# A change to a kernel

A Trainium2 kernel in Tile for eight cores. Each change is traced through the code before it is run; then its result is given, and at the end why.

## The inputs

From the reference program:

~~~python
kernel_name = 'mk_hybrid_d1_jaxref_r8_1b6fe1'
~~~

The reference program's inputs, by name, type and shape, before any split over the cores:

~~~text
L0_attn_a_hidden_states: bfloat16 [8, 256, 256]
L0_attn_a_q_a_w: bfloat16 [192, 256]
L0_attn_a_q_a_ln_w: bfloat16 [192]
L0_attn_a_q_a_ln_b: bfloat16 [192]
L0_attn_a_q_b_w: bfloat16 [2048, 192]
L0_attn_a_q_rope_w: bfloat16 [1024, 192]
L0_attn_a_kv_a_w: bfloat16 [128, 256]
L0_attn_a_kv_a_ln_w: bfloat16 [64]
L0_attn_a_kv_a_ln_b: bfloat16 [64]
L0_attn_a_kv_b_w: bfloat16 [4096, 64]
L0_attn_a_o_w: bfloat16 [256, 2048]
L0_attn_b_W_in: bfloat16 [1024, 256]
L0_attn_b_conv_w: bfloat16 [512, 512]
L0_attn_b_W_x: bfloat16 [160, 512]
L0_attn_b_W_dt: bfloat16 [512, 128]
L0_attn_b_b_dt: bfloat16 [512]
L0_attn_b_D: bfloat16 [512]
L0_attn_b_W_out: bfloat16 [256, 512]
L0_ffn_gate_cp: bfloat16 [2033]
L0_ffn_up_cp: bfloat16 [2033]
L0_ffn_down_cp: bfloat16 [2033]
~~~

## The kernel

This version passes the check below.

~~~python
import math
import ml_dtypes
import numpy as np
import concourse.bass as bass
from concourse import mybir
from concourse.masks import make_identity
F32 = mybir.dt.float32
BF = mybir.dt.bfloat16
AF = mybir.ActivationFunctionType
ALU = mybir.AluOpType
NCORES = 8
NT = 8
N_CP = 2033
N_SAMPLES = 262144
EPS = 1e-5
SCALE = 1.0 / math.sqrt(192.0)
ALLAX = ("core_a", "core_b", "hbm")
def input_shard_spec():
    return {
        "L0_attn_a_hidden_states": (ALLAX, None, None),
        "L0_attn_a_q_b_w": (ALLAX, None),
        "L0_attn_a_q_rope_w": (ALLAX, None),
        "L0_attn_a_kv_b_w": (ALLAX, None),
        "L0_attn_a_o_w": (None, ALLAX),
        "L0_attn_b_W_in": (None, "hbm"),
        "L0_attn_b_conv_w": (("core_a", "core_b"), None),
        "L0_attn_b_D": (("core_a", "core_b"),),
        "L0_attn_b_W_out": (ALLAX, None),
    }
def _spline_table():
    t = np.linspace(0.0, N_CP - 1.0, N_SAMPLES, dtype=np.float64)
    i = np.clip(np.floor(t).astype(np.int64), 0, N_CP - 2)
    f = (t - i).astype(np.float32).astype(np.float64)
    f2, f3 = f * f, f * f * f
    w = [0.5 * (-f + 2 * f2 - f3), 0.5 * (2 - 5 * f2 + 3 * f3), 0.5 * (f + 4 * f2 - 3 * f3), 0.5 * (-f2 + f3)]
    n = np.arange(N_SAMPLES)
    row, col = n // 256, n % 256
    core, p = row // 128, row % 128
    beta = np.zeros((NCORES, 128, NT, 256), np.float64)
    for k in range(4):
        idx = np.clip(i + k - 1, 0, N_CP - 1)
        tap = idx - (254 * core + 2 * p - 3)
        assert tap.min() >= 0 and tap.max() < NT
        np.add.at(beta, (core, p, tap, col), w[k])
    return beta.reshape(NCORES * 128, NT * 256).astype(ml_dtypes.bfloat16)
def _rope_tables():
    inv = 1.0 / 10000.0 ** (np.arange(0, 64, 2, dtype=np.float32) / 64)
    fr = np.outer(np.arange(256, dtype=np.float32), inv)
    emb = np.concatenate([fr, fr], -1)
    cos, sin = np.cos(emb), np.sin(emb)
    sgn = np.concatenate([-np.ones(32), np.ones(32)])
    ssin = sin * sgn
    cq = np.concatenate([cos.T, cos.T], 0)
    sq = np.concatenate([ssin.T, ssin.T], 0)
    ck = np.concatenate([cos[:128], cos[128:]], 1)
    sk = np.concatenate([ssin[:128], ssin[128:]], 1)
    bf = ml_dtypes.bfloat16
    return np.concatenate([cq, sq], 1).astype(bf), np.concatenate([ck, sk], 1).astype(bf)
def _run(streams):
    live = list(streams)
    while live:
        live.sort(key=lambda st: st[0])
        dt = next(live[0][1], None)
        if dt is None:
            live.pop(0)
        else:
            live[0][0] += dt
def kernel(tc, ins, outs):
    nc = tc.nc
    I = {k.replace("L0_", ""): v for k, v in ins.items()}
    out = outs[0]
    V, S, G, T = nc.vector, nc.scalar, nc.gpsimd, nc.tensor
    ENG = mybir.EngineType
    beta_d = nc.inline_tensor(_spline_table(), name="beta_tab")
    rq_np, rk_np = _rope_tables()
    ropeq_d = nc.inline_tensor(rq_np, name="ropeq_tab")
    ropek_d = nc.inline_tensor(rk_np, name="ropek_tab")
    zero_d = nc.inline_tensor(np.zeros((4, 15), ml_dtypes.bfloat16), name="zero_tab")
    cpd = nc.dram_tensor("cp_pad", [3 * 2048 + 15], BF)
    with tc.sbuf_pool(name="wp", bufs=1) as W, tc.sbuf_pool(name="wk", bufs=2) as K, \
            tc.psum_pool(name="ps", bufs=1) as PS, tc.manual_schedule():
        def st(shape, dt, name):
            return W.tile(shape, dt, name=name)
        def bank(i, dt=F32):
            return PS.tile([128, 512] if dt == F32 else [128, 1024], dt, name="b%d" % i, tag="b%d" % i, bufs=1)
        rs_ = st([96, 2, 256], BF, "rs")
        ra = st([96, 8, 512], BF, "ra")
        qs = st([96, 2, 128], BF, "qs")
        qa = st([96, 8, 256], BF, "qa")
        vs = st([128, 256], BF, "vs")
        va = st([128, 8, 256], BF, "va")
        fs = st([128, 768], BF, "fs")
        fa = st([128, 8, 768], BF, "fa")
        bs = st([128, 384], BF, "bs")
        ba = st([128, 8, 384], BF, "ba")
        os_ = st([128, 2, 256], BF, "os")
        oa = [st([128, 8, 256], BF, "oa%d" % b) for b in range(2)]
        x = st([128, 2, 256], BF, "x")
        qbw = st([128, 2, 192], BF, "qbw")
        kvbw = st([128, 4, 64], BF, "kvbw")
        qrw = st([128, 192], BF, "qrw")
        qaw = st([96, 2, 256], BF, "qaw")
        kvaw = st([128, 256], BF, "kvaw")
        ropek = st([128, 256], BF, "ropek")
        ow = st([128, 2, 256], BF, "ow")
        qlw = st([96, 2], BF, "qlw")
        qlb = st([96, 2], BF, "qlb")
        klw = st([128, 1], BF, "klw")
        klb = st([128, 1], BF, "klb")
        cw = st([128, 3, NT], BF, "cw")
        beta = st([128, NT, 256], BF, "beta")
        wix = st([128, 4, 128], BF, "wix")
        wiz = st([128, 128], BF, "wiz")
        cvw = st([128, 512], BF, "cvw")
        wo = st([32, 512], BF, "wo")
        dvec = st([128, 1], BF, "dvec")
        ropeq = st([128, 512], BF, "ropeq")
        nc.sync.dma_start(out=x[:], in_=I["attn_a_hidden_states"][0].rearrange("(b p) h -> p b h", p=128))
        nc.sync.dma_start(out=qrw[:], in_=I["attn_a_q_rope_w"][:, :])
        nc.sync.dma_start(out=qbw[:], in_=I["attn_a_q_b_w"].rearrange("(h d) l -> d h l", d=128))
        nc.sync.dma_start(out=kvbw[:], in_=I["attn_a_kv_b_w"].rearrange("(h d) l -> d h l", d=128))
        nc.sync.dma_start(out=qaw[:], in_=I["attn_a_q_a_w"].rearrange("(c p) h -> p c h", p=96))
        nc.sync.dma_start(out=kvaw[:], in_=I["attn_a_kv_a_w"][:, :])
        nc.sync.dma_start(out=ow[:], in_=I["attn_a_o_w"].rearrange("(c p) d -> p c d", p=128))
        nc.sync.dma_start(out=ropek[:], in_=ropek_d[:, :])
        pid = nc.sync.partition_id()
        with nc.allow_non_contiguous_dma(reason="per-partition norm vectors"):
            nc.sync.dma_start(out=qlw[:], in_=I["attn_a_q_a_ln_w"].rearrange("(c p) -> p c", p=96))
            nc.sync.dma_start(out=qlb[:], in_=I["attn_a_q_a_ln_b"].rearrange("(c p) -> p c", p=96))
        ident = st([128, 128], BF, "ident")
        make_identity(nc, ident[:])
        for m, nm in enumerate(("ffn_gate_cp", "ffn_up_cp", "ffn_down_cp")):
            G.dma_start(out=cpd[15 + 2048 * m:15 + 2048 * m + N_CP].rearrange("(o n) -> o n", o=1), in_=I[nm].rearrange("(o n) -> o n", o=1))
        G.dma_start(out=bass.AP(cpd, 0, [[2048, 4], [1, 15]]), in_=zero_d[:, :])
        nc.sync.dma_start(out=cw[:], in_=bass.AP(cpd, pid * 254 + 12, [[2, 128], [2048, 3], [1, NT]]))
        nc.sync.dma_start(out=ropeq[:], in_=ropeq_d[:, :])
        nc.sync.dma_start(out=beta[:], in_=beta_d[bass.ds(pid * 128, 128), :].rearrange("p (j h) -> p j h", j=NT))
        nc.sync.dma_start(out=cvw[:], in_=I["attn_b_conv_w"][:, :])
        nc.sync.dma_start(out=wiz[:], in_=I["attn_b_W_in"][bass.ds((pid // 2) * 128 + 512, 128), :])
        nc.sync.dma_start(out=wix[:], in_=I["attn_b_W_in"][0:512, :].rearrange("(c p) h -> p c h", p=128))
        mhalf = st([128, 1], F32, "mhalf")
        V.memset(mhalf[:], -0.5)
        epst = st([128, 1], F32, "epst")
        V.memset(epst[:], EPS)
        ones = st([128, 1], F32, "ones")
        V.memset(ones[:], 1.0)
        kle = st([128, 4], F32, "kle")
        V.memset(kle[:, 0:1], 1.0)
        V.memset(kle[:, 1:2], 0.0)
        V.memset(kle[:, 2:3], 1.0)
        V.memset(kle[:, 3:4], 0.0)
        qlf = st([96, 4], F32, "qlf")
        warm = st([128, 1], F32, "warm")
        S.activation(warm[:], ones[:], AF.Sqrt, bias=epst[:])
        perm = st([128, 256], BF, "perm")
        for h in range(2):
            V.tensor_copy(perm[:, h * 64:h * 64 + 64], ident[:, (1 - h) * 64:(1 - h) * 64 + 64])
            for u in range(2):
                d0, s0 = 128 + h * 64 + u * 32, (1 - h) * 64 + (1 - u) * 32
                V.tensor_copy(perm[:, d0:d0 + 32], ident[:, s0:s0 + 32])
        def rstd_pow(mv):
            ve = K.tile([128, 1], F32, name="ve")
            V.tensor_scalar(ve[:], mv[:, 1:2], EPS, None, op0=ALU.add)
            rs = K.tile([128, 1], F32, name="rs")
            G.tensor_tensor(rs[:], ve[:], mhalf[:], op=ALU.pow)
            return rs
        def rstd_sqrt(mv, n):
            sd = K.tile([128, n], F32, name="sd%d" % n)
            S.activation(sd[:], mv[:, :, 1], AF.Sqrt, bias=epst[:])
            rs = K.tile([128, n], F32, name="rq%d" % n)
            V.reciprocal(rs[:], sd[:])
            return rs
        def stats(src, dst):
            s6 = K.tile([128, 6], F32, name="s6")
            V.bn_stats(s6[:], src)
            V.bn_aggr(dst, s6[:])
        with tc.collective(replica_groups=[list(range(NCORES))],
                           shared_outs=[qa[:], va[:], fa[:], ba[:], oa[0][:], oa[1][:], ra[:]], sems=7) as cc:
            def bcast(i, dst, src):
                inc = cc.remote_dma_broadcast_einops(dst, src, remote_sem=cc.sems[i], repeat="R p f -> S p R f")
                cc.wait_inc(cc.sems[i], inc, acquire=[dst])
            def busy(n):
                pz = bank(7)
                for _ in range(n):
                    T.matmul(pz[:], lhsT=ident[:], rhs=x[:].rearrange("p b h -> p (b h)"), start=True, stop=True)
            pr = bank(4, BF)
            for c in range(2):
                for k in range(2):
                    T.transpose(pr[0:96, c * 256 + k * 128:c * 256 + k * 128 + 128], qrw[:, c * 96:c * 96 + 96], perm[:, k * 128:k * 128 + 128])
            S.activation(rs_[:].rearrange("p c f -> p (c f)"), pr[0:96, 0:512], AF.Copy)
            bcast(6, ra[:], rs_[:].rearrange("p c f -> p (c f)"))
            mvx = st([128, 2, 2], F32, "mvx")
            rx = st([128, 2], F32, "rx")
            sx = st([128, 2], F32, "sx")
            for b in range(2):
                stats(x[:, b, :], mvx[:, b, :])
                S.activation(sx[:, b:b + 1], mvx[:, b, 1:2], AF.Sqrt, bias=epst[:])
            pa = bank(3)
            for c in range(2):
                for h in range(2):
                    T.matmul(pa[0:96, c * 128 + h * 64:c * 128 + h * 64 + 64], lhsT=qbw[:, h, c * 96:c * 96 + 96],
                             rhs=kvbw[:, 2 * h, :], start=True, stop=True)
            S.activation(qs[:].rearrange("p c f -> p (c f)"), pa[0:96, 0:256], AF.Copy)
            bcast(0, qa[:], qs[:].rearrange("p c f -> p (c f)"))
            G.dma_start(out=klw[0:64, :], in_=I["attn_a_kv_a_ln_w"].rearrange("(p o) -> p o", o=1))
            G.dma_start(out=klb[0:64, :], in_=I["attn_a_kv_a_ln_b"].rearrange("(p o) -> p o", o=1))
            G.dma_start(out=dvec[:], in_=I["attn_b_D"].rearrange("(p o) -> p o", o=1))
            G.dma_start(out=wo[:], in_=I["attn_b_W_out"][:, :])
            xn = st([128, 2, 256], BF, "xn")
            for b in range(2):
                V.reciprocal(rx[:, b:b + 1], sx[:, b:b + 1])
                V.tensor_scalar(xn[:, b, :], x[:, b, :], mvx[:, b, 0:1], rx[:, b:b + 1], op0=ALU.subtract, op1=ALU.mult)
            pw = bank(0, BF)
            wat = st([128, 2, 320], BF, "wat")
            for hb in range(2):
                for c in range(2):
                    T.transpose(pw[:, hb * 320 + c * 96:hb * 320 + c * 96 + 96], qaw[:, c, hb * 128:hb * 128 + 128], ident[0:96, 0:96])
                T.transpose(pw[:, hb * 320 + 192:hb * 320 + 320], kvaw[:, hb * 128:hb * 128 + 128], ident[:])
            S.activation(wat[:].rearrange("p a b -> p (a b)"), pw[:, 0:640], AF.Copy)
            xt = st([128, 2, 256], BF, "xt")
            for b in range(2):
                px = bank(5 + b, BF)
                for hb in range(2):
                    T.transpose(px[:, hb * 128:hb * 128 + 128], xn[:, b, hb * 128:hb * 128 + 128], ident[:])
                V.tensor_copy(xt[:, :, b * 128:b * 128 + 128], px[:, 0:256].rearrange("p (a s) -> p a s", a=2))
            qn = st([128, 2, 192], BF, "qn")
            kc = st([128, 2, 193], BF, "kc")
            V.memset(kc[:, :, 192:193], 1.0)
            V.tensor_copy(qlf[:, 0:2], qlw[:])
            V.tensor_copy(qlf[:, 2:4], qlb[:])
            mvq = st([128, 2, 2], F32, "mvq")
            mvk = st([128, 2, 2], F32, "mvk")
            plk = bank(2)
            plq = bank(1)
            plq1 = bank(4)
            for b in range(2):
                for hb in range(2):
                    T.matmul((plq, plq1)[b][:, 0:192], lhsT=xt[:, hb, b * 128:b * 128 + 128], rhs=wat[:, hb, 0:192], start=(hb == 0), stop=(hb == 1))
            for b in range(2):
                for hb in range(2):
                    T.matmul(plk[:, b * 128:b * 128 + 128], lhsT=xt[:, hb, b * 128:b * 128 + 128], rhs=wat[:, hb, 192:320], start=(hb == 0), stop=(hb == 1))
            pr2 = bank(3, BF)
            for h in range(2):
                for c in range(2):
                    T.transpose(pr2[:, h * 256 + c * 128:h * 256 + c * 128 + 128], ow[:, c, h * 128:h * 128 + 128], ident[:])
            busy(5)
            for b in range(2):
                stats((plq, plq1)[b][:, 0:192], mvq[:, b, :])
            sq = K.tile([128, 2], F32, name="sdq")
            S.activation(sq[:], mvq[:, :, 1], AF.Sqrt, bias=epst[:])
            for b in range(2):
                stats(plk[:, b * 128:b * 128 + 64], mvk[:, b, :])
            sk_ = K.tile([128, 2], F32, name="sdk")
            S.activation(sk_[:], mvk[:, :, 1], AF.Sqrt, bias=epst[:])
            rq = K.tile([128, 2], F32, name="rqq")
            V.reciprocal(rq[:], sq[:])
            nmq = K.tile([128, 1], F32, name="nmq")
            V.scalar_tensor_tensor(out=nmq[:], in0=mvq[:, 1, 0:1], scalar=-1.0, in1=rq[:, 1:2], op0=ALU.mult, op1=ALU.mult)
            S.activation(qn[:, 1, :], plq1[:, 0:192], AF.Identity, scale=rq[:, 1:2], bias=nmq[:])
            V.tensor_scalar(qn[:, 0, :], plq[:, 0:192], mvq[:, 0, 0:1], rq[:, 0:1], op0=ALU.subtract, op1=ALU.mult)
            pq = [bank(6, BF), bank(0, BF)]
            for b in (1, 0):
                for c in range(2):
                    T.transpose(pq[c][0:96, b * 128:b * 128 + 128], qn[:, b, c * 96:c * 96 + 96], ident[:])
            rk = K.tile([128, 2], F32, name="rqk")
            V.reciprocal(rk[:], sk_[:])
            nmk = K.tile([128, 2], F32, name="nmk")
            V.scalar_tensor_tensor(out=nmk[:], in0=mvk[:, :, 0], scalar=-1.0, in1=rk[:], op0=ALU.mult, op1=ALU.mult)
            for b in range(2):
                S.activation(kc[:, b, 128:192], plk[:, b * 128:b * 128 + 64], AF.Identity, scale=rk[:, b:b + 1], bias=nmk[:, b:b + 1])
            owt = st([128, 2, 256], BF, "owt")
            qt = st([96, 2, 256], BF, "qt")
            V.tensor_scalar(qt[:, 0, :], pq[0][0:96, 0:256], qlf[:, 0:1], qlf[:, 2:3], op0=ALU.mult, op1=ALU.add)
            S.activation(qt[:, 1, :], pq[1][0:96, 0:256], AF.Identity, scale=qlf[:, 1:2], bias=qlf[:, 3:4])
            S.activation(kc[:, :, 0:64], kc[:, :, 128:192], AF.Copy)
            busy(2)
            ck = ropek[:, 0:128].rearrange("p (b d) -> p b d", b=2)
            sk = ropek[:, 128:256].rearrange("p (b d) -> p b d", b=2)
            pkv = plk[:, 0:256].rearrange("p (b d) -> p b d", b=2)
            k1 = K.tile([128, 2, 64], BF, name="k1")
            k2 = K.tile([128, 2, 64], BF, name="k2")
            V.tensor_tensor(k1[:], pkv[:, :, 64:128], ck, op=ALU.mult)
            V.tensor_tensor(k2[:, :, 0:32], pkv[:, :, 96:128], sk[:, :, 0:32], op=ALU.mult)
            V.tensor_tensor(k2[:, :, 32:64], pkv[:, :, 64:96], sk[:, :, 32:64], op=ALU.mult)
            V.tensor_tensor(kc[:, :, 64:128], k1[:], k2[:], op=ALU.add)
            for e in range(2):
                h = slice(64 * e, 64 * e + 64)
                for i, v in enumerate((klw, klb)):
                    V.tensor_copy(kle[h, 2 * e + i:2 * e + i + 1], v[0:64, :])
            for v in (klw, klb):
                V.tensor_copy(v[64:128, :], v[0:64, :])
            dg = st([128, NT, 3, 128], BF, "dg")
            cwb = st([128, NT * 3], BF, "cwb")
            G.tensor_copy(cwb[:].rearrange("p (j m) -> p j m", m=3), cw[:].rearrange("p m j -> p j m"))
            G.affine_select(out=dg[:].rearrange("p j m r -> p (j m) r"),
                            in_=cwb[:].unsqueeze(2).to_broadcast([128, NT * 3, 128]),
                            compare_op=ALU.is_equal, fill=0.0, base=0, pattern=[[0, NT * 3], [-1, 128]], channel_multiplier=1)
            kt = st([128, 2, 256], BF, "kt")
            def keys_t():
                pk = [bank(6, BF), bank(5, BF)]
                for e in range(2):
                    for b in range(2):
                        T.transpose(pk[e][:, b * 128:b * 128 + 128], kc[:, b, e * 64:e * 64 + 128], ident[:])
                V.tensor_scalar(kt[:, 0, :], pk[0][:, 0:256], kle[:, 0:1], kle[:, 1:2], op0=ALU.mult, op1=ALU.add)
                S.activation(kt[:, 1, :], pk[1][:, 0:256], AF.Identity, scale=kle[:, 2:3], bias=kle[:, 3:4])
            def prep_v():
                S.activation(owt[:].rearrange("p a b -> p (a b)"), pr2[:, 0:512], AF.Copy)
                pv = bank(5)
                for h in range(2):
                    T.matmul(pv[h * 64:h * 64 + 64, 0:256], lhsT=kvbw[:, 2 * h + 1, :], rhs=owt[:, h, :], start=True, stop=True)
                S.activation(vs[:], pv[:, 0:256], AF.Copy)
                bcast(1, va[:], vs[:])
            def prep_b():
                cvd = st([128, 512], BF, "cvd")
                V.tensor_scalar(cvd[:], cvw[:], dvec[:, 0:1], None, op0=ALU.mult)
                pc = bank(0, BF)
                for k in range(4):
                    T.transpose(pc[:, k * 128:k * 128 + 128], cvd[:, k * 128:k * 128 + 128], ident[:])
                T.transpose(pc[:, 512:640], wiz[:], ident[:])
                for k in range(4):
                    T.transpose(pc[:, 640 + k * 32:640 + k * 32 + 32], wo[:, k * 128:k * 128 + 128], ident[0:32, 0:32])
                cvt = st([128, 4, 128], BF, "cvt")
                V.tensor_copy(cvt[:].rearrange("p a b -> p (a b)"), pc[:, 0:512])
                V.tensor_copy(bs[:, 128:384], pc[:, 512:768])
                yield
                pm = bank(2)
                for k in range(4):
                    T.matmul(pm[:, 0:128], lhsT=wix[:, k, :], rhs=cvt[:, k, :], start=(k == 0), stop=(k == 3))
                V.tensor_copy(bs[:, 0:128], pm[:, 0:128])
                bcast(3, ba[:], bs[:])
                yield
            def prep_f():
                for hb in range(2):
                    pf = bank(7)
                    for j in range(NT):
                        T.matmul(pf[:, 0:384], lhsT=beta[:, j, hb * 128:hb * 128 + 128], rhs=dg[:, j, :, :].rearrange("p m r -> p (m r)"),
                                 start=(j == 0), stop=(j == NT - 1))
                        if j == 3:
                            yield
                    S.activation(fs[:, hb * 384:hb * 384 + 256], pf[:, 0:256], AF.Copy)
                    S.activation(fs[:, hb * 384 + 256:hb * 384 + 384].rearrange("p (q d) -> p q d", q=4),
                                 pf[:, 256:384].rearrange("p (d q) -> p q d", q=4), AF.Copy)
                    if hb == 1:
                        bcast(2, fa[:], fs[:])
                    yield
            qav = qa[:].rearrange("p r (c f) -> p r c f", c=2)
            rav = ra[:].rearrange("p r (c f) -> p r c f", c=2)
            qe = st([128, 8, 256], BF, "qe")
            qo = st([128, 8, 256], BF, "qo")
            ctxT = st([128, 8, 256], BF, "ctxT")
            rcs = st([128, 32], F32, "rcs")
            x1 = st([128, 2, 256], F32, "x1")
            x2 = st([128, 2, 256], F32, "x2")
            x3 = st([128, 2, 256], F32, "x3")
            cosb = ropeq[:, 0:256].unsqueeze(1).to_broadcast([128, 2, 256])
            sinb = ropeq[:, 256:512].unsqueeze(1).to_broadcast([128, 2, 256])
            v2 = lambda t: t.rearrange("p (u s) -> p u s", u=2)
            def q_mm(d, k):
                p_ = bank(k)
                for u in range(2):
                    for c in range(2):
                        T.matmul(p_[:, u * 256:u * 256 + 256], lhsT=(qav[:, 2 * d + u, c, :], rav[:, 2 * d + u, c, 0:128], rav[:, 2 * d + u, c, 128:256])[k], rhs=qt[:, c, :],
                                 start=(c == 0), stop=(c == 1))
                return p_
            def q_abs(d):
                p_ = q_mm(d, 0)
                g2 = slice(2 * d, 2 * d + 2)
                S.activation(qe[0:64, g2, :], v2(p_[0:64, :]), AF.Copy)
                S.activation(qo[64:128, g2, :], v2(p_[64:128, :]), AF.Copy)
            def q_rope(d, eng, between=None):
                g2 = slice(2 * d, 2 * d + 2)
                ts = []
                for k, tab in ((1, cosb), (2, sinb)):
                    p_ = q_mm(d, k)
                    t_ = K.tile([128, 2, 256], BF, name="t%d" % k)
                    V.tensor_tensor(t_[:], v2(p_[:]), tab, op=ALU.mult)
                    ts.append(t_)
                    if between is not None:
                        between[k - 1]()
                eng.tensor_tensor(qo[0:64, g2, :], ts[0][0:64], ts[1][0:64], op=ALU.add)
                eng.tensor_tensor(qe[64:128, g2, :], ts[0][64:128], ts[1][64:128], op=ALU.add)
            def scores(p):
                pts = []
                for e in range(2):
                    ps_ = bank(3 + e)
                    for kb in range(2):
                        T.matmul(ps_[:, kb * 256:kb * 256 + 256], lhsT=kt[:, e, kb * 128:kb * 128 + 128], rhs=(qe, qo)[e][:, p, :], start=True, stop=True)
                    pt_ = K.tile([128, 2, 256], BF, name="pt", bufs=6)
                    S.activation(pt_[:].rearrange("p a b -> p (a b)"), ps_[:], AF.Exp, scale=SCALE)
                    pts.append(pt_)
                return pts
            def pvals(p, pts):
                pc_ = bank(5)
                for e in range(2):
                    for qb in range(2):
                        o0 = (qb * 2 + e) * 65
                        for kb in range(2):
                            T.matmul(pc_[:, o0:o0 + 65], lhsT=pts[e][:, kb, qb * 128:qb * 128 + 128], rhs=kc[:, kb, 128:193], start=(kb == 0), stop=(kb == 1))
                pcv = pc_[:, 0:260].rearrange("p (g f) -> p g f", f=65)
                rc = rcs[:, 4 * p:4 * p + 4].unsqueeze(2)
                V.reciprocal(rc, pcv[:, :, 64:65])
                cx = K.tile([128, 4, 64], BF, name="cx", bufs=3)
                V.tensor_tensor(cx[:], pcv[:, :, 0:64], rc.to_broadcast([128, 4, 64]), op=ALU.mult)
                return cx
            def ctx_t(p, cx):
                px_ = bank(6, BF)
                cxf = cx[:].rearrange("p g f -> p (g f)")
                for qb in range(2):
                    T.transpose(px_[:, qb * 128:qb * 128 + 128], cxf[:, qb * 128:qb * 128 + 128], ident[:])
                dst = ctxT[:, p, :] if isinstance(p, int) else ctxT[:, p, :].rearrange("p o q -> p (o q)")
                V.tensor_scalar(dst, px_[:, 0:256], klw[:, 0:1], klb[:, 0:1], op0=ALU.mult, op1=ALU.add)
            def o_mm(po, p):
                for b in range(2):
                    T.matmul(po[b][:, 0:256], lhsT=ctxT[:, p, b * 128:b * 128 + 128], rhs=va[:, p, :], start=(p == 0), stop=(p == 7))
            def x1_add(po, b):
                V.tensor_tensor(x1[:, b, :], po[b][:, 0:256], x[:, b, :], op=ALU.add)
            def attention():
                q_rope(0, V, [lambda: q_abs(0), keys_t])
                S.activation(warm[:], ones[:], AF.Exp)
                q_rope(1, G)
                prep_v()
                pb_, pf_ = prep_b(), prep_f()
                pts, cxs = {}, {}
                po = None
                for p in range(11):
                    d = p // 2 + 2
                    if p < 8:
                        pts[p] = scores(p)
                    if p == 0:
                        q_abs(1)
                    if d < 4:
                        if p % 2 == 0:
                            q_rope(d, G)
                        else:
                            q_abs(d)
                    if 1 <= p < 5:
                        next(pf_)
                    if 1 <= p <= 8:
                        cxs[p - 1] = pvals(p - 1, pts.pop(p - 1))
                    if p == 8:
                        S.activation(warm[:], ones[:], AF.Silu)
                    if p in (6, 7):
                        next(pb_)
                    if 2 <= p <= 9:
                        ctx_t(p - 2, cxs.pop(p - 2))
                    if p == 5:
                        po = [bank(7), bank(1)]
                        o_mm(po, 0)
                        o_mm(po, 1)
                    if p >= 5:
                        o_mm(po, p - 3)
                return po
            def attention_max():
                with tc.For_i(0, 8) as p:
                    pcx = bank(5)
                    for e in range(2):
                        for qb in range(2):
                            ps_ = bank(3)
                            T.matmul(ps_[:, 0:256], lhsT=(qe, qo)[e][:, bass.ds(p, 1), qb * 128:qb * 128 + 128].rearrange("p o q -> p (o q)"), rhs=kt[:, e, :], start=True, stop=True)
                            mx = K.tile([128, 1], F32, name="mx")
                            V.reduce_max(mx[:], ps_[:, 0:256], axis=mybir.AxisListType.X)
                            nm = K.tile([128, 1], F32, name="nm")
                            V.tensor_scalar(nm[:], mx[:], -SCALE, None, op0=ALU.mult)
                            pe = K.tile([128, 256], BF, name="pe")
                            S.activation(pe[:], ps_[:, 0:256], AF.Exp, scale=SCALE, bias=nm[:])
                            pp = bank(4, BF)
                            for kb in range(2):
                                T.transpose(pp[:, kb * 128:kb * 128 + 128], pe[:, kb * 128:kb * 128 + 128], ident[:])
                            pet = K.tile([128, 256], BF, name="pet")
                            V.tensor_copy(pet[:], pp[:, 0:256])
                            o0 = (qb * 2 + e) * 65
                            for kb in range(2):
                                T.matmul(pcx[:, o0:o0 + 65], lhsT=pet[:, kb * 128:kb * 128 + 128], rhs=kc[:, kb, 128:193], start=(kb == 0), stop=(kb == 1))
                    pcv = pcx[:, 0:260].rearrange("p (g f) -> p g f", f=65)
                    rc = K.tile([128, 4], F32, name="rcm")
                    V.reciprocal(rc[:].unsqueeze(2), pcv[:, :, 64:65])
                    cx = K.tile([128, 4, 64], BF, name="cx", bufs=3)
                    V.tensor_tensor(cx[:], pcv[:, :, 0:64], rc[:].unsqueeze(2).to_broadcast([128, 4, 64]), op=ALU.mult)
                    ctx_t(bass.ds(p, 1), cx)
                po = [bank(7), bank(1)]
                for p in range(8):
                    o_mm(po, p)
                for b in range(2):
                    x1_add(po, b)
            fav = fa[:].rearrange("p r (b f) -> p r b f", b=2)
            bav = ba[:].rearrange("p r (k f) -> p r k f", k=3)
            BANKS = ((6, 3, 0, 1), (5, 4, 2, 7))
            hts = [st([128, 2, 128], BF, "ht%d" % b) for b in range(2)]
            its = [st([128, 8, 128], BF, "it%d" % b) for b in range(2)]
            def norm(b, xin, plain):
                mv = K.tile([128, 1, 2], F32, name="mv")
                stats(xin[:, b, :], mv[:, 0, :])
                yield 0.5
                rs = rstd_sqrt(mv, 1) if plain else rstd_pow(mv[:, 0, :])
                yield 0.65
                xn_ = K.tile([128, 256], BF, name="xnb")
                V.tensor_scalar(xn_[:], xin[:, b, :], mv[:, 0, 0:1], rs[:, 0:1], op0=ALU.subtract, op1=ALU.mult)
                yield 0.35
                pt = bank(BANKS[b][0], BF)
                for hb in range(2):
                    T.transpose(pt[:, hb * 128:hb * 128 + 128], xn_[:, hb * 128:hb * 128 + 128], ident[:])
                yield 0.3
                S.activation(hts[b][:], pt[:, 0:256].rearrange("p (a s) -> p a s", a=2), AF.Copy)
                yield 0.4
            def gated(b, xin, xout, nblk, gate_l, up_l, down_r):
                ht, it_ = hts[b], its[b]
                tb, gb, ub, db = BANKS[b]
                def proj(bk, wl, j):
                    p_ = bank(bk)
                    for u in range(4):
                        for hb in range(2):
                            T.matmul(p_[:, u * 128:u * 128 + 128], lhsT=wl(j + u, hb), rhs=ht[:, hb, :], start=(hb == 0), stop=(hb == 1))
                    return p_
                def act(pg, pu, j):
                    sg = K.tile([128, 512], BF, name="sg", bufs=4)
                    S.activation(sg[:], pg[:], AF.Silu)
                    yield 0.5
                    V.tensor_tensor(it_[:, j:j + 4, :].rearrange("p a b -> p (a b)"), pu[:], sg[:], op=ALU.mult)
                n4 = nblk // 4
                pgs, pus = [None] * n4, [None] * n4
                pgs[0] = proj(gb, gate_l, 0)
                yield 0.45
                pus[0] = proj(ub, up_l, 0)
                yield from act(pgs[0], pus[0], 0)
                if n4 > 1:
                    pgs[1] = proj(tb, gate_l, 4)
                    yield 0.45
                    pus[1] = proj(gb, up_l, 4)
                    yield from act(pgs[1], pus[1], 4)
                pd = bank(db)
                for j in range(nblk):
                    if j == nblk - 4:
                        yield 0.6
                    T.matmul(pd[:, 0:256], lhsT=it_[:, j, :], rhs=down_r(j), start=(j == 0), stop=(j == nblk - 1))
                yield 0.6
                V.tensor_tensor(xout, pd[:, 0:256], xin[:, b, :], op=ALU.add)
                yield 0.4
            def ffn(b, xin, xout):
                yield from gated(b, xin, xout, 8,
                                 lambda j, hb: fav[:, j, hb, 0:128],
                                 lambda j, hb: fav[:, j, hb, 128:256],
                                 lambda j: fav[:, :, j % 2, 256 + (j // 2) * 32:256 + (j // 2) * 32 + 32])
            def mixer(b):
                yield from gated(b, x2, x3[:, b, :], 4,
                                 lambda j, hb: bav[:, 2 * j + hb, 1, :],
                                 lambda j, hb: bav[:, 2 * j + hb, 0, :],
                                 lambda j: bav[:, :, 2, j * 32:j * 32 + 32])
            def final(b):
                yield from norm(b, x3, False)
                yield from ffn(b, x3, os_[:, b, :])
                bcast(4 + b, oa[b][:], os_[:, b, :])
                nc.sync.dma_start(out=out[:, b * 128:b * 128 + 128, :].rearrange("r p h -> p r h"), in_=oa[b][:])
            def before(b, plain):
                yield from norm(b, x1, plain)
                yield from ffn(b, x1, x2[:, b, :])
                yield from norm(b, x2, plain)
                if b == 0:
                    yield from mixer(0)
                if plain:
                    S.activation(warm[:], ones[:], AF.Silu)
            def after(b):
                if b == 1:
                    yield from mixer(1)
                yield from final(b)
            flag = st([1, 1], mybir.dt.int32, "flag")
            regs = []
            def check():
                m = st([128, 4], F32, "m")
                V.tensor_reduce(m[:, 0:1], rcs[:], axis=mybir.AxisListType.X, op=ALU.max)
                V.tensor_reduce(m[:, 1:2], rcs[:], axis=mybir.AxisListType.X, op=ALU.min)
                V.tensor_scalar(m[:, 2:3], m[:, 0:1], 1e30, None, op0=ALU.is_gt)
                V.tensor_scalar(m[:, 3:4], m[:, 1:2], 1e-30, None, op0=ALU.is_lt)
                yield 0.5
                pb = bank(7)
                T.matmul(pb[0:1, 0:2], lhsT=ones[:], rhs=m[:, 2:4], start=True, stop=True)
                yield 0.3
                fsum = st([1, 1], F32, "fsum")
                V.tensor_reduce(fsum[:], pb[0:1, 0:2], axis=mybir.AxisListType.X, op=ALU.add)
                V.tensor_copy(flag[:], fsum[:])
                yield 3.5
                regs.append(nc.values_load(flag[:], min_val=0, max_val=256))
            po = attention()
            def first(b):
                x1_add(po, b)
                yield 0.35
                yield from before(b, False)
            _run([[0.0, first(0)], [2.7, first(1)], [0.9, check()]])
            with tc.If(regs[0] > 0):
                attention_max()
                for b in range(2):
                    _run([[0.0, before(b, True)]])
            _run([[0.0, after(0)], [0.0, after(1)]])
~~~

## The check

Each version is built for the chip and then run in the instruction-level simulator with its race detector on. The run must end, and the outputs must be finite and agree with the reference within bounds. A version can fail by a data race, a semaphore race, a deadlock, NaN or inf, wrong values, a read of memory that it has not written, or a refusal by the build. The simulator fills memory that was never written with NaN and refuses most reads of bytes that still belong to an earlier tile. Tile gives a tile its slot at its first write; tiles of one tag take their slots in the order in which the code first writes them, while other ready work may be reordered; a deadlock over slots is found when the kernel is built.

## Change 1, to the kernel above

~~~diff
--- before.py
+++ after.py
@@ -121,12 +121,12 @@
         nc.sync.dma_start(out=kvbw[:], in_=I["attn_a_kv_b_w"].rearrange("(h d) l -> d h l", d=128))
         nc.sync.dma_start(out=qaw[:], in_=I["attn_a_q_a_w"].rearrange("(c p) h -> p c h", p=96))
         nc.sync.dma_start(out=kvaw[:], in_=I["attn_a_kv_a_w"][:, :])
-        nc.sync.dma_start(out=ow[:], in_=I["attn_a_o_w"].rearrange("(c p) d -> p c d", p=128))
-        nc.sync.dma_start(out=ropek[:], in_=ropek_d[:, :])
-        pid = nc.sync.partition_id()
         with nc.allow_non_contiguous_dma(reason="per-partition norm vectors"):
             nc.sync.dma_start(out=qlw[:], in_=I["attn_a_q_a_ln_w"].rearrange("(c p) -> p c", p=96))
             nc.sync.dma_start(out=qlb[:], in_=I["attn_a_q_a_ln_b"].rearrange("(c p) -> p c", p=96))
+        pid = nc.sync.partition_id()
+        nc.sync.dma_start(out=ropek[:], in_=ropek_d[:, :])
+        nc.sync.dma_start(out=ow[:], in_=I["attn_a_o_w"].rearrange("(c p) d -> p c d", p=128))
         ident = st([128, 128], BF, "ident")
         make_identity(nc, ident[:])
         for m, nm in enumerate(("ffn_gate_cp", "ffn_up_cp", "ffn_down_cp")):
@@ -239,10 +239,6 @@
             for b in range(2):
                 for hb in range(2):
                     T.matmul(plk[:, b * 128:b * 128 + 128], lhsT=xt[:, hb, b * 128:b * 128 + 128], rhs=wat[:, hb, 192:320], start=(hb == 0), stop=(hb == 1))
-            pr2 = bank(3, BF)
-            for h in range(2):
-                for c in range(2):
-                    T.transpose(pr2[:, h * 256 + c * 128:h * 256 + c * 128 + 128], ow[:, c, h * 128:h * 128 + 128], ident[:])
             busy(5)
             for b in range(2):
                 stats((plq, plq1)[b][:, 0:192], mvq[:, b, :])
@@ -283,12 +279,6 @@
             V.tensor_tensor(k2[:, :, 0:32], pkv[:, :, 96:128], sk[:, :, 0:32], op=ALU.mult)
             V.tensor_tensor(k2[:, :, 32:64], pkv[:, :, 64:96], sk[:, :, 32:64], op=ALU.mult)
             V.tensor_tensor(kc[:, :, 64:128], k1[:], k2[:], op=ALU.add)
-            for e in range(2):
-                h = slice(64 * e, 64 * e + 64)
-                for i, v in enumerate((klw, klb)):
-                    V.tensor_copy(kle[h, 2 * e + i:2 * e + i + 1], v[0:64, :])
-            for v in (klw, klb):
-                V.tensor_copy(v[64:128, :], v[0:64, :])
             dg = st([128, NT, 3, 128], BF, "dg")
             cwb = st([128, NT * 3], BF, "cwb")
             G.tensor_copy(cwb[:].rearrange("p (j m) -> p j m", m=3), cw[:].rearrange("p m j -> p j m"))
@@ -297,6 +287,12 @@
                             compare_op=ALU.is_equal, fill=0.0, base=0, pattern=[[0, NT * 3], [-1, 128]], channel_multiplier=1)
             kt = st([128, 2, 256], BF, "kt")
             def keys_t():
+                for e in range(2):
+                    h = slice(64 * e, 64 * e + 64)
+                    for i, v in enumerate((klw, klb)):
+                        V.tensor_copy(kle[h, 2 * e + i:2 * e + i + 1], v[0:64, :])
+                for v in (klw, klb):
+                    V.tensor_copy(v[64:128, :], v[0:64, :])
                 pk = [bank(6, BF), bank(5, BF)]
                 for e in range(2):
                     for b in range(2):
@@ -304,6 +300,10 @@
                 V.tensor_scalar(kt[:, 0, :], pk[0][:, 0:256], kle[:, 0:1], kle[:, 1:2], op0=ALU.mult, op1=ALU.add)
                 S.activation(kt[:, 1, :], pk[1][:, 0:256], AF.Identity, scale=kle[:, 2:3], bias=kle[:, 3:4])
             def prep_v():
+                pr2 = bank(7, BF)
+                for h in range(2):
+                    for c in range(2):
+                        T.transpose(pr2[:, h * 256 + c * 128:h * 256 + c * 128 + 128], ow[:, c, h * 128:h * 128 + 128], ident[:])
                 S.activation(owt[:].rearrange("p a b -> p (a b)"), pr2[:, 0:512], AF.Copy)
                 pv = bank(5)
                 for h in range(2):
@@ -418,7 +418,6 @@
                 q_rope(0, V, [lambda: q_abs(0), keys_t])
                 S.activation(warm[:], ones[:], AF.Exp)
                 q_rope(1, G)
-                prep_v()
                 pb_, pf_ = prep_b(), prep_f()
                 pts, cxs = {}, {}
                 po = None
@@ -428,6 +427,7 @@
                         pts[p] = scores(p)
                     if p == 0:
                         q_abs(1)
+                        prep_v()
                     if d < 4:
                         if p % 2 == 0:
                             q_rope(d, G)
~~~

### Trace

1. The diff, hunk by hunk.
- Sync queue: `qlw`, `qlb`, `pid`, `ropek`, `ow` are put in a new order, with `ow` now after `ropek`.
- `pr2 = bank(3, BF)` and its four transposes of `ow` leave the stretch before `busy(5)`. Bank 3 loses one tile.
- The copies into `kle` and into `klw[64:128]`, `klb[64:128]` leave the stretch after the `kc[:, :, 64:128]` add.
- The same copies now open `keys_t`, before `pk`.
- `prep_v` now makes `pr2 = bank(7, BF)` and transposes `ow` itself. Bank 7 gains one tile.
- In `attention`, `prep_v()` moves from after `q_rope(1, G)` to p == 0, after `scores(0)` and `q_abs(1)`. With it move the bank 5 tile `pv` and `bcast(1, va[:], vs[:])` on `cc.sems[1]`.

2. The load order. Does any load use `pid` before it exists? The first user is `cw`, through `pid * 254 + 12`, then `beta` and `wiz`. All three are issued on `nc.sync` after the new place of `pid`. `ropek`, `ow`, `qlw` and `qlb` do not use it. The `allow_non_contiguous_dma` block still encloses the same two loads. Each load fills its own `st` tile (pool W, bufs=1), so no two share bytes.

3. Who reads `ow`, and is its load before that read? The only readers are the four transposes, now in `prep_v`, far later in the code. The transpose depends on the DMA's write as a tile access, so it waits for that DMA's completion and does not rely on queue order. `ropek` is first read by `V.tensor_tensor(k1[:], ...)` through `ck`; its load is also earlier in the code. `qlw` and `qlb` are read into `qlf`, and their loads only move earlier.

4. Bank 3 after the removal. Its tiles were `pa`, `pr2`, then `scores` with `bank(3 + e)`. Now they are `pa`, then `scores(0)` e=0. `pa` is last read by the Copy into `qs`, earlier in the code than `scores(0)`. The slot passes from `pa` to `ps_` once that read is done. The removed block carried no wait that another reader needed: `busy(5)` writes bank 7 from `ident` and `x`, and `stats` reads banks 1 and 4.

5. Bank 7 with its new tile. The order of first writes is: `busy(5)`'s `pz`, `busy(2)`'s `pz`, `pr2` at p=0, `pf` for hb=0 at p=1, `pf` for hb=1, then `po[0]` at p=5. Could `pf` overwrite `pr2` before it is read? `pf_` is a generator created before the loop, but its body starts only at `next(pf_)`, under `if 1 <= p < 5`. The only reader of `pr2` is the Copy into `owt` inside `prep_v`, at p=0. So `pf`'s first matmul comes later and must wait for that Copy to free the slot.

6. Does generator progress leave bank 7 clear by p=5? `prep_f` yields at j == 3 and after the copies, for hb=0 and hb=1. That is four yields, consumed at p=1, 2, 3, 4. At p=4 the hb=1 copies into `fs` and `bcast(2, ...)` are emitted. `po = [bank(7), bank(1)]` at p=5 follows them. The count is unchanged.

7. Shape and dtype of the moved transposes. `ow[:, c, h * 128:h * 128 + 128]` is 128×128 bf16, and `pr2` is bf16 with 1024 columns, 2 KiB, one bank. Columns 0 to 511 are written, in unit-step runs of 128 at even offsets. The Trainium skill's PSUM page says a 2-byte transpose lands at its own addresses when every pair is an aligned word; that holds here. Such a transpose overwrites and never adds, so the `busy` contents of bank 7 do not enter. The later `pf` group begins with `start=(j == 0)`, which clears the bits of the bank.

8. `pv = bank(5)`. Before it is `pk[1]` from `keys_t`, read by the Identity into `kt[:, 1, :]`. After it is `pvals(0)`'s `pc_`, at p=1. The read of `pv` into `vs` sits at p=0, between them. The bank 5 order stays `pk[1]`, `pv`, `pc_`.

9. Can PE and ScalarE wait on each other around p=0? PE order: scores(0) into banks 3 and 4, `q_abs(1)` into bank 0, four transposes into bank 7, two `pv` matmuls, then `q_rope(2)`. ScalarE order: two Exps, two copies for `q_abs(1)`, Copy to `owt`, Copy to `vs`. Each ScalarE step needs a PE step listed before its partner, and the `pv` matmuls need only `owt`, whose inputs are the transposes. Every wait points backward in the code, so no cycle forms.

10. Does GpSimd change order? Its adds for `q_rope(1, G)` stay before `bcast(1)`, and those for `q_rope(2, G)`, also at p=0 but after `prep_v()`, stay after it. scores(0) reads `qe[:, 0, :]` and `qo[:, 0, :]`, filled by `q_rope(0, V, ...)` and `q_abs(0)`. `vs` therefore needs no later GpSimd work. The broadcast order remains 6, 0, 1, 2, 3, 4, 5 on every core, each with its own semaphore, so no two increments share one. `va` is first read by `o_mm(po, 0)` at p=5, after the `acquire=[dst]` wait was placed. Which queue `wait_inc` sits on is not printed; the one program runs on all cores.

11. The `kle` copies. Are they before all readers? `between[1]()` calls `keys_t` in `q_rope(0, V, ...)` for k=2. In `keys_t` the copies precede `kt[:, 0, :]` and `kt[:, 1, :]`, the only readers of `kle`. The four memsets of `kle` are far earlier. Rows 0–63 of columns 0 and 1 take `klw` and `klb`; rows 64–127 of columns 2 and 3 take the same. The rest keeps 1.0 and 0.0. The values match the former ones.

12. `klw[64:128]` and `klb[64:128]` are first read by `ctx_t(0, ...)` at p=2, also reachable in `attention_max`, both after `keys_t`. Rows 0–63 come from `G.dma_start`, issued before. The copies have one SBUF input each, so the VectorE hang between two-input instructions with different start quadrants does not apply. Their VectorE neighbours are the k=2 multiply, with one PSUM and one SBUF input, and the `kt` scalar op, with PSUM data.

13. Names. `pr2` is used only in `prep_v`. In `keys_t`, `e`, `h`, `i`, `v` are locals; `klw`, `klb`, `kle` are closure variables. No later line reads the outer `h` or `v` of the removed loop. No SBUF tile is added.

14. Weighing. No stale read, slot cycle, changed value or illegal operand was found. The riskiest new access is the transposes into bank 7 between `busy` and `prep_f`; `if 1 <= p < 5` together with the `owt` Copy at p=0 closes it. The version is expected to pass; the remaining doubt lies in the unprinted `wait_inc` placement.

Verdict before the run: it passes the check (chance of passing: 94 in 100).

### Result

The version passed the check.

## Why change 1 passed

A near version deadlocked:

~~~text
concourse.bass_interp.DeadlockException: Deadlock detected!
Tile b3_391 (needed by I-392, InstMatmult from kernel.py::387) is waiting for a slot of tag 'b3' (without tag= or offset=, a tile's tag is its name) of pool 'ps' (bufs=1); all of that tag's slots are held by b3_261.
If the tiles on a line above must be live at the same time, raise bufs= for their tag or give some of them another tag.
Core 0, ins I-393, InstMatmult from kernel.py::387 deadlocked waiting for instruction I-392, InstMatmult from kernel.py::387 to start in instruction I-393
[cut]
~~~

From that version to this one:

~~~diff
--- before.py
+++ after.py
@@ -240,8 +240,4 @@
                 for hb in range(2):
                     T.matmul(plk[:, b * 128:b * 128 + 128], lhsT=xt[:, hb, b * 128:b * 128 + 128], rhs=wat[:, hb, 192:320], start=(hb == 0), stop=(hb == 1))
-            pr2 = bank(3, BF)
-            for h in range(2):
-                for c in range(2):
-                    T.transpose(pr2[:, h * 256 + c * 128:h * 256 + c * 128 + 128], ow[:, c, h * 128:h * 128 + 128], ident[:])
             busy(5)
             for b in range(2):
@@ -305,4 +301,8 @@
                 S.activation(kt[:, 1, :], pk[1][:, 0:256], AF.Identity, scale=kle[:, 2:3], bias=kle[:, 3:4])
             def prep_v():
+                pr2 = bank(7, BF)
+                for h in range(2):
+                    for c in range(2):
+                        T.transpose(pr2[:, h * 256 + c * 128:h * 256 + c * 128 + 128], ow[:, c, h * 128:h * 128 + 128], ident[:])
                 S.activation(owt[:].rearrange("p a b -> p (a b)"), pr2[:, 0:512], AF.Copy)
                 pv = bank(5)
~~~

The place most likely to break is the slot of `pr2`. Its only reader is `S.activation(owt[:]...` in `prep_v`, called at `p == 0` after `pts[p] = scores(p)`.

In the near version `pr2 = bank(3, BF)` was written before `busy(5)`, so it held the single `b3` slot. `scores(0)` takes `bank(3 + e)` first, and its matmul had to wait for a Copy that the code issues only later, on ScalarE after the Exps of `scores(0)`. The message shows this: b3_391, needed by I-392, waits while b3_261 holds the slot. The message does not name the tiles, but by the hunks' line numbers kernel.py::387 is the matmul in `scores`, so b3_391 is the score tile. b3_261 is then `pr2`, the one earlier tile of that tag whose reader had not yet been issued. I-393 waits behind I-392.

Here `pr2 = bank(7, BF)` sits inside `prep_v`, with its transposes directly before the Copy. Bank 3 passes from `pa` to the scores. Bank 7 is free after `busy(2)`, and `prep_f` first takes it under `if 1 <= p < 5`, after the Copy. In the kernel before the change, calling `prep_v()` before the loop freed bank 3 in time.

The rule, from the check's text and the message: with bufs=1 a tag's next tile waits until its holder is released, and tiles are first written in code order. The near version's deadlock gives no program, so nothing reaches a chip.

The trace in hindsight. The forecast was right. Step 5 decided it, with steps 4 and 9: bank 7 passes from `busy(2)` to `pr2` to `pf`, and no wait points forward.

Step 10 is false at "so no two increments share one": every slot takes 2 from each of eight senders, 16 in all (32 for a Shared destination). Only separate broadcasts have separate slots.

Step 10 and step 14 left `wait_inc` placement open. By default that call executes nothing and holds no engine; this core's later accesses to `va` wait. So that doubt falls away.

Step 9 is false at "need only `owt`": the `pv` matmuls also read `kvbw` and need the bank 5 slot, which the Identity into `kt[:, 1, :]` frees. Both come from earlier code, so its conclusion stands.

Step 12's reason is too narrow. The second instruction of that hang may have a single SBUF input, if it runs in a 2-port mode. The conclusion stands because no VectorE instruction around the copies has two SBUF inputs that start in different quadrants. The trace never says that leaving `pr2` in bank 3 would deadlock. The result settles only that this build and simulation passed.

To carry over. When the consumer of a bufs=1 PSUM tile is moved later in the code, list every other first write to that tag between the tile's first write and its last read. Move the producer next to the consumer, into a bank free over that stretch, if one is found.
